# A change to a kernel

A Trainium2 kernel in raw Bass. Each change is traced through the code before it is run; then its result is given, and at the end why.

## The inputs

From the reference program:

~~~python
kernel_name = 'mk_gnn_ffn_d1_gnn_r8_7fe556'
~~~

The reference program's inputs, by name, type and shape:

~~~text
x: float32 [6250, 512]
src: int32 [106250]
dst: int32 [106250]
L0_gnn_W_self: float32 [512, 512]
L0_gnn_b_self: float32 [512]
L0_gnn_W_neigh: float32 [512, 512]
L0_gnn_gamma: float32 [512]
L0_gnn_beta: float32 [512]
L0_gnn_alpha: float32 []
L0_ffn_w_gate: float32 [1408, 512]
L0_ffn_w_up: float32 [1408, 512]
L0_ffn_w_down: float32 [512, 1408]
~~~

## The kernel

This version passes the check below. Parts that the changes do not touch are left out, as marked.

~~~python
from contextlib import ExitStack
import numpy as np
import concourse.bass as bass
from concourse import mybir
ALU = mybir.AluOpType
ACT = mybir.ActivationFunctionType
F32 = mybir.dt.float32
F16 = mybir.dt.float16
I32 = mybir.dt.int32
AX = mybir.AxisListType
RMAX = bass.bass_isa.ReduceOp.max
P = 128
EPS = 1e-5
XSCALE = 1024.0
RSQRT_GUESS = float(0x5F1FFFF9 - (1 << 31))
RSQRT_FIRST, RSQRT_GAIN = 2.38924456, 0.703952253
EXPONENT_BITS = 0x7F800000
TWICE_BIAS_BITS = float(0x7F000000)
STEPS = 18
PER_LOAD = 3
LOADS = STEPS // PER_LOAD
TICKS = 18
BIG = float(1 << 17)
FAR = 20000.0
def after(eng, s, n):
    if n > 0:
        eng.wait_ge(s, n)
def build(nc, x, src, dst, W_self, b_self, W_neigh, gamma, beta, alpha, w_gate, w_up, w_down, out):
    N, D = x.shape
    E = src.shape[0]
    FFN = w_gate.shape[0]
    KT = D // P
    FT = FFN // P
    NG = FT * KT
    BLOCKS = -(-N // P)
    LAST = N - (BLOCKS - 1) * P
    PASS = STEPS * P
    EP = 125
    SEG = 17
    EROW = E // EP
    NSEG = EROW // SEG
    assert EP * NSEG * SEG == E
    GROUP = 7
    GROUPS = BLOCKS // GROUP
    assert GROUP * GROUPS == BLOCKS
    SIZE = [1] + [4] * 12
    FIRST = [sum(SIZE[:c]) for c in range(len(SIZE))]
    CHUNKS = len(SIZE)
    assert sum(SIZE) == BLOCKS
    WIDTH = [min(N - f * P, n * P) for f, n in zip(FIRST, SIZE)]
    CHUNK_OF = [c for c in range(CHUNKS) for _ in range(SIZE[c])]
    HELD_X, HELD_Y = 8, KT
    HELD = HELD_X + HELD_Y + FT
    HELD_BLOCKS = [7, 10, 12, 15, 18, 20, 23, 26, 28, 31, 34, 36] + list(range(BLOCKS - FT, BLOCKS))
    assert len(HELD_BLOCKS) == HELD
    NTH_HELD = {b: d for d, b in enumerate(HELD_BLOCKS)}
    LATER = [b for b in range(BLOCKS) if b not in NTH_HELD]
    NTH_LATER = {b: n for n, b in enumerate(LATER)}
    LATER_AT = [3, 6, 9, 12]
    HELD_IN = [6, 5, 4, 4, 4]
    HELD_FIRST = 5
    assert sum(HELD_IN) == HELD and HELD_BLOCKS[0] >= len(HELD_IN) + 2
    HELD_AT = {}
    d = 0
    for t, count in enumerate(HELD_IN):
        quarters = [(d + q // KT, q % KT) for q in range(count * KT)]
        ahead = HELD_FIRST * KT if t == 0 else 0
        HELD_AT[t, -1] = quarters[:ahead]
        for n, quarter in enumerate(quarters[ahead:]):
            HELD_AT.setdefault((t, 2 + n * 16 // len(quarters[ahead:])), []).append(quarter)
        d += count
    LANES = 6
    FROM_LANES = 5
    GROUPS_OF = {"up": KT, "down": FT, "own": KT, "out": 1}
    XJR, X1R = 2, 12
    sums_left = [(c, kind, i, w) for c in range(CHUNKS)
                 for kind, n in (("up", FT), ("down", 2)) for i in range(n) for w in range(2)]
    own_left = [b for b in LATER if b >= FROM_LANES]
    FSTEPS, BEFORE, in_bank, turn = [], {}, [None] * LANES, 0
    AT = {}
    PACE, EVEN = 38.0, 35.0
    pos, own_free, outs_left = 5.12, [0] * (FROM_LANES + XJR), []
    while sums_left or outs_left or any(in_bank):
        turn += 1
        for bank_of in range(LANES):
            if turn < bank_of:
                continue
            held_sums, g = in_bank[bank_of] or (None, 0)
# ... lines 89 to 103 left out
                    continue
                if held_sums:
                    BEFORE[job] = held_sums
                held_sums, g = job, 0
            c, kind, i, w = held_sums
            if c and (kind, i, g, w) == ("up", 0, 0, 0):
                pos = max(pos, FIRST[c] + SIZE[c] + 1 + 19.2 / TICKS, 7.1)
            t, k = int(pos), int((pos - int(pos)) * TICKS)
            AT.setdefault((t, k), []).append(len(FSTEPS))
            FSTEPS.append((c, kind, i, g, w, bank_of))
            in_bank[bank_of] = (held_sums, g + 1)
            if (kind, g) == ("own", KT - 1):
                own_free[NTH_LATER[i] + XJR] = pos + 0.25
            pos += (2 if kind == "own" else 1 if kind == "out" else 0.58 if c == 0 else SIZE[c] / 4) / (PACE if t < BLOCKS - FT else EVEN)
    assert not own_left
    SID = {key[:5]: s for s, key in enumerate(FSTEPS)}
    NSTEPS = len(FSTEPS)
    TAKES = {}
    for s, (c, kind, i, g, w, bank_of) in enumerate(FSTEPS):
        if kind == "down":
            TAKES.setdefault((c, g), s)
    for t in range(2, BLOCKS + 2):
        c = CHUNK_OF[t - 2]
        ups_of = [[at for at, steps in AT.items() for s in steps if FSTEPS[s][0] == n and FSTEPS[s][1] == "up"] for n in (c - 2, c)]
        assert c < 2 or max(ups_of[0]) < (t, 12), (t, max(ups_of[0]))
        assert min(ups_of[1]) >= (t + 1, 1), (t, min(ups_of[1]))
    SLOT_OF = {s: t for (t, k), steps in AT.items() for s in steps}
    AGG_AT = [[] for _ in range(TICKS)]
    for j in range(STEPS):
        AGG_AT[2 + j * (TICKS - 2) // STEPS].append(j)
    def is_last(kind, g):
        return kind == "own" or g == GROUPS_OF[kind] - 1
    BY_VECTOR, NTH = {}, {}
    counts, products = [0, 0], 0
    for s, (c, kind, i, g, w, bank_of) in enumerate(FSTEPS):
# ... lines 139 to 143 left out
    HIGH_AT = {SID[c, "up", f, KT - 1, 1] + 3: (c, f) for c in range(CHUNKS) for f in range(FT)}
    ends = [SID[c, "up", f, KT - 1, 1] for c in range(CHUNKS) for f in range(FT)]
    LOW_AT = {a + min(6, b - a - 1): divmod(u, FT) for u, (a, b) in enumerate(zip(ends, ends[2:] + [NSTEPS + 6] * 2))}
    DN_NTH = {key: n + 1 for n, key in enumerate(sorted(
# ... lines 148 to 151 left out
    LAST_DOWN = [max(SID[c, "down", i, FT - 1, w] for i in range(2) for w in range(2)) for c in range(CHUNKS)]
    assert len(HIGH_AT) == len(LOW_AT) == CHUNKS * FT and max(LOW_AT) < NSTEPS
    assert all(b - a > 3 for a, b in zip(ends, ends[2:]))
    AT_OF = {s: at for at, steps in AT.items() for s in steps}
# ... lines 156 to 161 left out
    TURN_AT, ADD_TICK = {}, {}
# ... lines 163 to 171 left out
    OUT_SID = {i: s for s, (c, kind, i, g, w, bank_of) in enumerate(FSTEPS) if kind == "out"}
    assert list(OUT_SID) == list(range(FIRST[-1], BLOCKS))
    ADD_AT = {}
# ... lines 175 to 177 left out
    SLOTS = max(AT)[0] + 1
    def last_use_of_x1T(c):
        return max(SID[c, "up", i, KT - 1, w] for i in range(FT) for w in range(2)) + 1
    def last_use_of_hT(c, f):
        return max(SID[c, "down", i, f, w] for i in range(2) for w in range(2)) + 1
    RANGES_FROM = 9
    LOAD_AHEAD = 19
    TILE_AT, TURN_TILE_AT = {}, {}
# ... lines 186 to 193 left out
    TILE_BLOCK = {n: at for at, tiles in TILE_AT.items() for n in tiles}
    PIECES = [(0, 0, 16), (0, 16, 28), (0, 28, NG)] + [(1, lo, min(lo + 8, NG)) for lo in range(0, NG, 8)] + [
        (2, FT * i, FT * i + FT) for i in range(KT)]
    PIECE_AT = {}
# ... lines 198 to 202 left out
    table = nc.dram_tensor("node_table", (BLOCKS * P, 2 * D), F16, kind="Internal").ap()
    own_rows = nc.dram_tensor("own_rows", ((BLOCKS + 1) * P, D), F32, kind="Internal").ap()
    BIAS = BLOCKS * P
    xnt_rows = nc.dram_tensor("xnt_rows", (BLOCKS * P, D), F32, kind="Internal").ap()
    src_pad = nc.dram_tensor("src_pad", (E + PASS,), I32, kind="Internal").ap()
    dst_pad = nc.dram_tensor("dst_pad", (E + PASS,), F32, kind="Internal").ap()
    with ExitStack() as ctx:
        def sb(name, shape, dt):
            return ctx.enter_context(nc.sbuf_tensor(name, shape, dt))
        def bank(name):
            return ctx.enter_context(nc.psum_tensor(name, [P, 512], F32))
        def sem(name):
            return ctx.enter_context(nc.semaphore(name))
        rows = sb("rows", [P, STEPS, 2 * D], F16)
        tern = sb("tern", [P, 3, NG, P], F16)
        x1T = sb("x1T", [P, 2, 2, KT, 512], F16)
# ... lines 219 to 221 left out
        x1 = sb("x1", [P, X1R, D], F32)
        work = sb("work", [P, 6, D], F32)
        HSR = 3
# ... lines 225 to 276 left out
        XLAST = rows32[:, 2 * GROUP]
# ... lines 278 to 285 left out
        hsxflat = hsx[:, :, :].rearrange("p a b -> p (a b)").bitcast(F16)
        wcmp = hsxflat[:, 0:4 * D].rearrange("p (n s g k) -> p n s g k", n=2, s=2, g=KT)
        absolutes = hsxflat[:, 7 * D:8 * D].rearrange("p (g k) -> p g k", g=KT)
        WTR = 3
        wtern = hsxflat[:, 4 * D:7 * D].rearrange("p (n g k) -> p n g k", n=WTR, g=KT)
        work16 = work[:, :, :].rearrange("p a b -> p (a b)").bitcast(F16).rearrange("p (a b) -> p a b", b=2 * D)
        YR = 5
        ystage = [work16[:, i] for i in range(3)] + [hsxflat[:, i * D:(i + 2) * D] for i in (8, 10)]
        XTR = 6
        xnT_ring = [tile.rearrange("p (k n) -> p k n", k=KT) for i in range(3) for tile in (work[:, 3 + i], rows32[:, 15 + i])]
        held = [x1Tflat.bitcast(F32)[:, i * D:(i + 1) * D].rearrange("p (k n) -> p k n", k=KT) for i in range(HELD_X)]
        held += [yT[:, i, :].rearrange("p (k n) -> p k n", k=KT) for i in range(HELD_Y)]
        held += [hflat.bitcast(F32)[:, i * D:(i + 1) * D].rearrange("p (k n) -> p k n", k=KT) for i in range(FT)]
        def xb(i):
            return XLAST if i == BLOCKS - 1 else xgroup[(i // GROUP) % 3][:, i % GROUP]
        def xnT(i):
            return held[NTH_HELD[i]] if i in NTH_HELD else xnT_ring[NTH_LATER[i] % XTR]
# ... lines 303 to 307 left out
        YB = LANES
# ... lines 309 to 312 left out
        def nth_out(b):
            return (b % 2, b // 2) if b < BLOCKS - 2 else (2 + b % 2, 0)
        HSDR = 4
        hsd = [acc[:, i // 2, i % 2] for i in range(HSDR)]
        LOADED = [(0, 1), (1, 2), (2, 4), (4, 7)] + [(GROUP * g, GROUP * g + GROUP) for g in range(1, GROUPS)]
        STAT = LOADED
        ld_x = [sem(f"ld_x{g}") for g in range(len(LOADED))]
        ld_xlast, ld_dst, ld_pads, ld_const, ld_neigh, ld_self = (
            sem(n) for n in ("ld_xlast", "ld_dst", "ld_pads", "ld_const", "ld_neigh", "ld_self"))
        ld_w = [sem(f"ld_w{q}") for q in range(len(PIECES))]
        st_y = [sem(f"st_y{i}") for i in range(YR)]
        st_xt = [sem(f"st_xt{i}") for i in range(XTR)]
        st_bias = sem("st_bias")
        pool_c, pool_w, pool_rng, pool_max, pool_tern = (
            sem(n) for n in ("pool_c", "pool_w", "pool_rng", "pool_max", "pool_tern"))
        v_pro, v_stat, v_wmax, v_osc, v_ylo = (
            sem(n) for n in ("v_pro", "v_stat", "v_wmax", "v_osc", "v_ylo"))
# ... lines 330 to 334 left out
        ld_x1T = sem("ld_x1T")
# ... lines 336 to 343 left out
        v_dl, v_hot, v_degs, v_inv, v_h0, v_chain, v_t2, v_xx, v_x1, v_n1, v_lo1, v_hsd, v_own = (
            sem(n) for n in ("v_dl", "v_hot", "v_degs", "v_inv", "v_h0", "v_chain", "v_t2", "v_xx", "v_x1", "v_n1", "v_lo1", "v_hsd",
                             "v_own"))
        p_used, p_deg, p_sd, p_own, p_ff, p_t4 = (
            sem(n) for n in ("p_used", "p_deg", "p_sd", "p_own", "p_ff", "p_t4"))
        a_xx, a_neg, a_x1s, a_hi1, a_scaled, a_silu, a_hi, a_dn = (
            sem(n) for n in ("a_xx", "a_neg", "a_x1s", "a_hi1", "a_scaled", "a_silu", "a_hi", "a_dn"))
# ... lines 351 to 354 left out
        def out_bank(b):
            return f_ps[FSTEPS[OUT_SID[b]][5]] if b in OUT_SID else side_ps
        EARLY = len(HELD_IN)
        def sums(b):
            return f_ps[0] if b < EARLY and b % 2 else agg_ps
        def held_bank(d):
            return f_ps[(2 + d) % 4] if d < HELD_FIRST else f_ps[2 + d % 2]
        def halves(b):
            return hsx[:, (b + 1) % HSR, 0:D].bitcast(F16).rearrange("p (a d) -> p a d", a=2)
        def turned_used(eng, b):
            if b < FROM_LANES:
                eng.wait_ge(p_own, NTH_LATER[b] + 1)
            else:
                eng.wait_ge(p_ff, SID[CHUNK_OF[b], "own", b, KT - 1, 0] + 1)
        def ups(c, f):
            return c * FT + f
        block_ctx = ctx.enter_context(nc.Block())
        @block_ctx.sync
        def _(sp):
            def load_x(g):
                lo, hi = LOADED[g]
                buf = xgroup[(lo // GROUP) % 3][:, lo % GROUP:lo % GROUP + hi - lo]
                sp.dma_start(buf, x[lo * P:hi * P, :].rearrange("(t p) d -> p t d", p=P)).then_inc(ld_x[g], 16)
            def load_block(b):
                sp.wait_ge(a_xn, b - 3 * GROUP + 1)
                sp.dma_start(xb(b), x[b * P:(b + 1) * P, :]).then_inc(ld_x[b // GROUP + 3], 16)
            by_tile = [w.rearrange("(i p) (g k) -> p i g k", p=P, k=P) for w in (w_gate, w_up, w_down)]
            def load_piece(q):
                w, lo, hi = PIECES[q]
                if w:
                    sp.wait_ge(v_cmp, (w - 1) * FT + (hi - 1) // KT + 1)
                groups = KT if w < 2 else FT
                sp.dma_start(wstage[:, lo:hi].rearrange("p (i g) k -> p i g k", g=groups),
                             by_tile[w][:, lo // groups:hi // groups]).then_inc(ld_w[q], 16)
# ... lines 389 to 395 left out
            def load_edges(b):
                if b >= 2:
                    sp.wait_ge(gathered[LOADS - 1], (b - 1) * 16 * PER_LOAD)
                    sp.wait_ge(v_dl, b - 1)
                at = sp.value_load(rangei[0:1, b:b + 1], min_val=0, max_val=E)
                sp.dma_start(idx[:, b % 2, :], src_pad[bass.ds(at, PASS)].rearrange("(p e) -> p e", p=P)).then_inc(
                    ld_idx[b % 2], 16)
                sp.dma_start(dstv[:, b % 2, :], dst_pad[bass.ds(at, PASS)].rearrange("(p e) -> p e", p=P)).then_inc(
                    ld_dv[b % 2], 16)
# ... lines 405 to 433 left out
            def store_table(i):
                sp.wait_ge(a_yhi, i + 1)
                sp.wait_ge(v_ylo, i + 1)
                sp.dma_start(table[i * P:(i + 1) * P, :], ystage[i % YR]).then_inc(st_y[i % YR], 16)
            def turn_weights(n):
                w, i = divmod(n, FT)
                sp.wait_ge(pool_tern, n + 1)
                if n == FT:
                    sp.wait_ge(v_rng, 1)
                sp.dma_start_transpose(tern[:, w, i * KT:(i + 1) * KT, :], wtern[:, n % WTR].rearrange("p g k -> p (g k)")).then_inc(
                    ld_tern[n % WTR], 16)
            def store_turned(i):
                n = NTH_LATER[i]
                sp.wait_ge(a_xnT, i + 1)
                sp.dma_start(xnt_rows[i * P:(i + 1) * P, :], xnT(i).rearrange("p k n -> p (k n)")).then_inc(st_xt[n % XTR], 16)
# ... lines 449 to 464 left out
            for i in range(XTR):
                sp.wait_ge(st_xt[i], 16 * len(range(i, len(LATER), XTR)))
            sp.wait_ge(st_bias, 16)
            for i in range(WTR):
                sp.wait_ge(ld_tern[i], 16 * len(range(i, 3 * FT, WTR)))
            def overflow():
                passes, blocks_ = sp.alloc_register("sp_passes"), sp.alloc_register("sp_blocks")
# ... lines 472 to 496 left out
                            sp.sem_inc(sp_turn, 1)
                            sp.reg_add(blocks_, blocks_, 1)
            overflow()
            def begun(b):
                at = sp.value_load(rangei[0:1, 3 * BLOCKS + 1 + b:3 * BLOCKS + 2 + b], min_val=0, max_val=BIAS)
                return own_rows[bass.ds(at, P), :]
            def turn_x1(b, part):
                c = CHUNK_OF[b]
                n = (b - FIRST[c]) * P
                if part == 0:
                    sp.wait_ge(a_hi1, b + 1)
                    if c >= 2:
                        sp.wait_ge(p_ff, last_use_of_x1T(c - 2))
                    elif b == 0:
                        sp.wait_ge(p_sd, HELD_X)
                else:
                    sp.wait_ge(v_lo1, b + 1)
                sp.dma_start_transpose(x1T[:, c % 2, part, :, n:n + P], halves(b)[:, part]).then_inc(ld_x1T, 16)
            def load_own(b):
                if b >= HSR:
                    sp.wait_ge(v_x1, b - HSR + 1)
                if b >= 4:
                    sp.wait_ge(ld_x1T, 32 * (b - 3))
                n = LAST if b == BLOCKS - 1 else P
                sp.dma_start(hsx[:, b % HSR, 0:D], own_rows[b * P:(b + 1) * P, :] if b in NTH_HELD else begun(b)).then_inc(
                    ld_own[b % HSR], 16)
                sp.dma_start(hsx[0:n, b % HSR, D:], x[b * P:b * P + n, :]).then_inc(ld_own[b % HSR], 16)
            def load_turned(b):
                n = NTH_LATER[b]
                if n >= XJR:
                    turned_used(sp, LATER[n - XJR])
                sp.dma_start(xj[:, n % XJR].rearrange("p k n -> p (k n)"), xnt_rows[b * P:(b + 1) * P, :]).then_inc(
                    ld_xj[n % XJR], 16)
            def load_held(d):
                after(sp, st_hsd[d % HSDR], 16 * (d // HSDR))
                sp.dma_start(hsd[d % HSDR], begun(HELD_BLOCKS[d])).then_inc(ld_hsd[d % HSDR], 16)
            def store_held(d):
                sp.wait_ge(v_hsd, d + 1)
                b = HELD_BLOCKS[d]
                sp.dma_start(own_rows[b * P:(b + 1) * P, :], hsd[d % HSDR]).then_inc(st_hsd[d % HSDR], 16)
            def next_held(d):
                store_held(d)
                if d >= 1 and d + HSDR - 1 < HELD:
                    load_held(d + HSDR - 1)
            def store_out(b):
                sp.wait_ge(v_out, b + 1)
                n = LAST if b == BLOCKS - 1 else P
                sp.dma_start(out[b * P:b * P + n, :], outb[nth_out(b)[0]][0:n]).then_inc(st_out[nth_out(b)[0]], 16)
# ... lines 545 to 551 left out
            for t in range(SLOTS):
# ... lines 553 to 555 left out
                if t == len(HELD_IN):
                    for i in range(HSDR):
                        sp.wait_ge(st_hsd[i], 16 * len(range(i, HELD, HSDR)))
                for k in range(TICKS):
                    for d, quarter in HELD_AT.get((t, k), ()):
# ... lines 561 to 564 left out
                    for s in AT.get((t, k), ()):
                        c, kind, i, g, w, bank_of = FSTEPS[s]
                        if (kind, g) == ("own", KT - 1) and NTH_LATER[i] + XJR < len(LATER):
                            load_turned(LATER[NTH_LATER[i] + XJR])
                        for b in ADD_AT.get(s, ()):
                            store_out(b)
                    for part in range(2):
                        if k == 9 + 2 * part and 0 <= t - 2 < BLOCKS:
                            turn_x1(t - 2, part)
                    if k == 12 and t + 2 < BLOCKS:
                        load_edges(t + 2)
                    if k == 16 and t + 2 < BLOCKS:
                        load_own(t + 2)
                    if (t, k) in ADD_TICK:
                        store_out(ADD_TICK[t, k])
# ... lines 580 to 583 left out
        def _(pool):
# ... lines 585 to 603 left out
            def tern_tile(n):
                pool.wait_ge(v_cmp, n + 1)
                if n >= WTR:
                    pool.wait_ge(ld_tern[n % WTR], 16 * (n // WTR))
                pool.tensor_tensor(wtern[:, n % WTR], wcmp[:, n % 2, 0], wcmp[:, n % 2, 1], ALU.subtract).then_inc(pool_tern, 1)
# ... lines 609 to 620 left out
            for i in range(YR):
                pool.wait_ge(st_y[i], 16 * len(range(i, BLOCKS, YR)))
            for i in range(XTR):
                pool.wait_ge(st_xt[i], 16 * len(range(i, len(LATER), XTR)))
            def gather_load(of, load, s):
                for j in range(load * PER_LOAD, (load + 1) * PER_LOAD):
                    pool.indirect_dma_start(
                        out=rows[:, j, :], out_offset=None, in_=table[:, :],
                        in_offset=bass.IndirectOffsetOnAxis(ap=of[:, j:j + 1], axis=0)).then_inc(s, 16)
# ... lines 630 to 656 left out
        def _(pe):
            pe.sem_inc(o_used, 1)
            pe.wait_ge(pool_c, 4)
            def turn0(i):
                pe.wait_ge(a_xn, i + 1)
                after(pe, a_xnT, i - 1)
                for k in range(KT):
                    mm = pe.transpose(t_ps[i % 2][:, k * P:(k + 1) * P], xn[i % 3][:, k * P:(k + 1) * P], identf[:, :])
                mm.then_inc(p_t0, 1)
            def product(to, turned_rows, weight, k):
                return pe.matmul(to[:, :], turned_rows[:, k, :], weight[:, k, :], start=(k == 0), stop=(k == KT - 1),
                                 skip_group_check=True)
# ... lines 669 to 718 left out
            def weights_turned():
                for i in range(WTR):
                    pe.wait_ge(ld_tern[i], 16 * len(range(i, 3 * FT, WTR)))
            pe.wait_ge(v_rngi, 1)
            overflow()
            def degree(b):
                pe.wait_ge(v_degs, 3 * (b + 1))
                after(pe, v_inv, b)
                after(pe, v_out, turned_back[0])
                pe.matmul(side_ps[:, 0:1], degs[:, :], ones[:, 0:1], start=True, stop=True).then_inc(p_deg, 1)
            def sum_step(b, j):
                agg = sums(b)
                if j == 0:
                    pe.wait_ge(v_hot, b + 1)
                    after(pe, v_h0, b - 1 if b < EARLY else b)
                    if b == 1:
                        pe.wait_ge(v_hsd, HELD_FIRST)
                if j % PER_LOAD == 0:
                    pe.wait_ge(gathered[j // PER_LOAD], (b + 1) * 16 * PER_LOAD)
# ... lines 738 to 743 left out
            def held_part(d, k):
                if k == 0:
                    if d < KT:
                        n = max(i for i in range(BLOCKS) if f_ps[i % YB] is held_bank(d))
                        pe.wait_ge(a_yhi, n + 1)
                        pe.wait_ge(v_ylo, n + 1)
                    after(pe, v_hsd, d - 1)
                mm = product(held_bank(d), held[d], wself, k)
                if k == KT - 1:
                    mm.then_inc(p_sd, 1)
            def own_part(b, k):
                n = NTH_LATER[b]
                if k == 0:
                    after(pe, v_own, n)
                    pe.wait_ge(ld_xj[n % XJR], 16 * (n // XJR + 1))
                mm = product(own_ps, xj[:, n % XJR], wself, k)
                if k == KT - 1:
                    mm.then_inc(p_own, 1)
            turned_back = [0]
            def turn_out(b, degrees):
# ... lines 764 to 773 left out
                for k in range(KT):
                    mm = pe.transpose(out_bank(b)[:, k * P:(k + 1) * P], yT[:, k, t * P:(t + 1) * P], identf[:, :])
                mm.then_inc(p_t4 if c < CHUNKS - 1 else p_ff, 1)
            def step(s):
                if s == 0:
                    weights_turned()
                c, kind, i, g, w, bank_of = FSTEPS[s]
                width = WIDTH[c]
                to = f_ps[bank_of][:, 0:width]
                up = kind == "up"
                if kind == "own" and g:
                    product(f_ps[bank_of], xj[:, NTH_LATER[i] % XJR], wself, g).then_inc(p_ff, 1)
                    return
                if g:
                    before = SID[c, kind, i, g - 1, w]
                    if BY_VECTOR[before]:
                        pe.wait_ge(v_scaled, NTH[before])
                    else:
                        pe.wait_ge(a_scaled, NTH[before])
                elif (c, kind, i, w) not in BEFORE:
                    pe.wait_ge(v_hsd, HELD)
                    pe.wait_ge(v_h0, EARLY)
                    if bank_of == LANES - 1:
                        pe.wait_ge(v_own, FROM_LANES)
                else:
                    pc, pkind, pi, pw = BEFORE[c, kind, i, w]
                    if pkind == "own":
                        pe.wait_ge(v_own, NTH_LATER[pi] + 1)
                    elif pkind == "out":
                        pe.wait_ge(v_out, pi + 1)
                    elif pkind == "down":
                        if kind != "out":
                            pe.wait_ge(a_dn, DN_NTH[pc, pi, pw])
                    elif pw == 0:
                        pe.wait_ge(a_silu, ups(pc, pi) + 1)
                    else:
                        pe.wait_ge(v_h, ups(pc, pi) + 1)
                if kind == "out":
                    turn_out(i, BLOCKS)
                    return
                if kind == "own":
                    pe.wait_ge(ld_xj[NTH_LATER[i] % XJR], 16 * (NTH_LATER[i] // XJR + 1))
                    product(f_ps[bank_of], xj[:, NTH_LATER[i] % XJR], wself, g).then_inc(p_ff, 1)
                    return
                if up:
                    if g == 0 and w == 0 and i == 0:
                        last = FIRST[c] + SIZE[c]
                        pe.wait_ge(ld_x1T, 32 * last)
                    lhs = tern[:, w, i * KT + g, :]
                    parts = [x1T[:, c % 2, part, g, 0:width] for part in range(2)]
                else:
                    if s == TAKES[c, g]:
                        pe.wait_ge(v_hlo, ups(c, g) + 1)
                    lhs = tern[:, 2, (2 * i + w) * FT + g, :]
                    parts = [hT[:, part, g, 0:width] for part in range(2)]
                pe.matmul(to, lhs, parts[0], start=g == 0, stop=False, skip_group_check=True)
                pe.matmul(to, lhs, parts[1], start=False, stop=True, skip_group_check=True).then_inc(p_ff, 1)
            pe.wait_ge(v_scl, 1)
            pe.wait_ge(ld_self, 16 * KT)
# ... lines 833 to 852 left out
        def _(act):
            def stat_group(i):
                return next(g for g, (lo, hi) in enumerate(STAT) if i < hi)
            def normalised(i):
                act.wait_ge(v_stat, stat_group(i) + 1)
                after(act, p_t0, i - 2)
                act.activation(xn[i % 3], xb(i), ACT.Identity, bias=nmr[:, i:i + 1], scale=rstd[:, i:i + 1]).then_inc(a_xn, 1)
            def turned(i):
                act.wait_ge(p_t0, i + 1)
                if i in NTH_LATER:
                    n = NTH_LATER[i]
                    if n >= XTR:
                        act.wait_ge(p_y, LATER[n - XTR] + 1)
                        act.wait_ge(st_xt[n % XTR], 16 * (n // XTR))
                elif NTH_HELD[i] >= HELD_X + HELD_Y:
                    act.wait_ge(v_cmp, 2 * FT + NTH_HELD[i] - HELD_X - HELD_Y + 1)
                act.activation(xnT(i).rearrange("p k n -> p (k n)"), t_ps[i % 2][:, :], ACT.Copy).then_inc(a_xnT, 1)
            def y_high(i):
                act.wait_ge(p_y, i + 1)
                after(act, st_y[i % YR], 16 * (i // YR))
                if i == 0:
                    act.wait_ge(v_osc, 1)
                act.activation(ystage[i % YR][:, 0:D], y_ps[i % YB][:, :], ACT.Copy, scale=osc[:, 0:1]).then_inc(a_yhi, 1)
            def add_absolutes(n):
                w, i = divmod(n, FT)
                lo, hi = i * KT, (i + 1) * KT
                for q, (of, first, last) in enumerate(PIECES):
                    if of == w and first < hi and lo < last:
                        act.wait_ge(ld_w[q], 16)
                after(act, a_abs, n)
                for g in range(lo, hi):
                    ins = act.activation(absolutes[:, g - lo], wstage[:, g, :], ACT.Abs, accum_out=scl[:, w, g:g + 1])
                ins.then_inc(a_abs, 1)
# ... lines 886 to 900 left out
            def step(s):
                c, kind, i, g, w, bank_of = FSTEPS[s]
                width = WIDTH[c]
                ps = f_ps[bank_of][:, 0:width]
                up = kind == "up"
                j = i * KT + g if up else (2 * i + w) * FT + g
                if not is_last(kind, g):
                    if not BY_VECTOR[s]:
                        act.wait_ge(p_ff, s + 1)
                        act.activation(ps, ps, ACT.Copy, scale=ratio[:, w if up else 2, j:j + 1]).then_inc(a_scaled, 1)
                elif up and w == 0:
                    u = ups(c, i)
                    act.wait_ge(p_ff, s + 1)
                    after(act, v_h, u - 1)
                    if u == 0:
                        for n in range(HSDR):
                            act.wait_ge(st_hsd[n], 16 * len(range(n, HELD, HSDR)))
                    act.activation(acc[:, 0, u % 2, 0:width], ps, ACT.Silu, scale=scl[:, 0, j:j + 1]).then_inc(a_silu, 1)
                elif kind == "down" and not (c == CHUNKS - 1 and w):
                    act.wait_ge(p_ff, s + 1)
                    after(act, p_t4, FIRST[c])
                    act.activation(yT[:, 2 * i + w, 0:width], ps, ACT.Copy, scale=scl[:, 2, j:j + 1]).then_inc(a_dn, 1)
                if s in HIGH_AT:
                    hc, f = HIGH_AT[s]
                    u, width = ups(hc, f), WIDTH[hc]
                    act.wait_ge(v_h, u + 1)
                    if hc:
                        act.wait_ge(p_ff, last_use_of_hT(hc - 1, f))
                    else:
                        act.wait_ge(p_sd, HELD)
                    act.activation(hT[:, 0, f, 0:width], acc[:, 1, u % 2, 0:width], ACT.Copy).then_inc(a_hi, 1)
            def residual(b):
                act.wait_ge(ld_own[b % HSR], 32 * (b // HSR + 1))
                act.activation(hsx[:, b % HSR, D:], hsx[:, b % HSR, D:], ACT.Identity, bias=nmr[:, b:b + 1],
                               scale=rstd1[:, b:b + 1]).then_inc(a_xx, 1)
            def slope(b):
                act.wait_ge(v_t2, b + 1)
                after(act, v_xx, b)
                act.activation(neg, t2, ACT.Relu, scale=-1.0).then_inc(a_neg, 1)
            def norm_x1(b):
                act.wait_ge(v_n1, b + 1)
                after(act, v_lo1, b)
                act.activation(x1s, x1[:, b % X1R], ACT.Identity, bias=nmn[:, 0:1], scale=rsn[:, 1:2]).then_inc(a_x1s, 1)
            def high_x1(b):
                act.wait_ge(a_x1s, b + 1)
                act.wait_ge(v_h0, min(b + 2, BLOCKS))
                act.activation(halves(b)[:, 0], x1s, ACT.Copy, scale=XSCALE).then_inc(a_hi1, 1)
            for t in range(SLOTS):
                for k in range(TICKS):
                    for s in AT.get((t, k), ()):
                        step(s)
                    if k == 4 and t < BLOCKS:
                        residual(t)
                    if k == 7 and 0 <= t - 2 < BLOCKS:
                        norm_x1(t - 2)
                    if k == 9 and 0 <= t - 1 < BLOCKS:
                        slope(t - 1)
                    if k == 8 and 0 <= t - 2 < BLOCKS:
                        high_x1(t - 2)
        @block_ctx.vector
        def _(dve):
            dve.sem_inc(o_sum, 1)
            linked = [0]
            def link(ins):
                ins.then_inc(v_pro, 1)
                linked[0] += 1
                dve.wait_ge(v_pro, linked[0])
            def block_stats(b):
                src_ = xb(b)
                link(dve.bn_stats(st6p[:, :], src_))
                link(dve.bn_aggr(mv[:, b, :], st6p[:, :]))
            def group_scales(lo, hi):
# ... lines 973 to 985 left out
                dve.scalar_tensor_tensor(out=nmr[:, lo:hi], in0=mv[:, lo:hi, 0], scalar=-1.0, in1=y, op0=ALU.mult,
                                         op1=ALU.mult).then_inc(v_stat, 1)
            def largest_weight():
                dve.wait_ge(ld_neigh, 16)
                dve.tensor_reduce(wmax[:, 0:1], wneigh.rearrange("p k d -> p (k d)"), AX.X, ALU.max,
                                  apply_absolute_value=True).then_inc(v_wmax, 1)
            def table_scale():
                dve.wait_ge(pool_w, 1)
                link(dve.tensor_scalar(fsc[:, 0, :], wmaxa[:, :], 1e-30, None, ALU.max))
                link(dve.reciprocal(fsc[:, 1, :], fsc[:, 0, :]))
                link(dve.tensor_scalar(fsc[:, 2, :].bitcast(I32), fsc[:, 1, :].bitcast(I32), EXPONENT_BITS, None, ALU.bitwise_and))
                link(dve.tensor_scalar(osc[:, :], fsc[:, 2, :], 2.0 ** 6, None, ALU.mult))
                dve.sem_inc(v_osc, 1)
            def y_low(i):
                dve.wait_ge(a_yhi, i + 1)
                dve.scalar_tensor_tensor(out=ystage[i % YR][:, D:2 * D], in0=y_ps[i % YB][:, :], scalar=osc[:, 0:1],
                                         in1=ystage[i % YR][:, 0:D], op0=ALU.mult, op1=ALU.subtract).then_inc(v_ylo, 1)
            def over_blocks(v):
                return v[0:EP, None, :].broadcast_to((EP, BLOCKS, NSEG))
            def over_segs(v):
                return v[0:EP, :, None].broadcast_to((EP, BLOCKS, NSEG))
# ... lines 1007 to 1050 left out
            def compare_tile(n):
                w, i = divmod(n, FT)
                lo, hi = i * KT, (i + 1) * KT
                tile, scale = wstage[:, lo:hi, :], scl[:, w, lo:hi]
                dve.wait_ge(a_abs, n + 1)
                link(dve.tensor_scalar(scale, scale, 1.0 / P, EPS, ALU.mult, ALU.add))
                after(dve, pool_tern, n - 1)
                over = scale[:, :, None].broadcast_to((P, KT, P))
                dve.scalar_tensor_tensor(out=wcmp[:, n % 2, 0], in0=over, scalar=0.5, in1=tile, op0=ALU.mult, op1=ALU.is_lt)
                dve.scalar_tensor_tensor(out=wcmp[:, n % 2, 1], in0=over, scalar=-0.5, in1=tile, op0=ALU.mult,
                                         op1=ALU.is_gt).then_inc(v_cmp, 1)
            def largest_scales():
                dve.tensor_reduce(fmax[:, 0:1], scl[:, 0, :], AX.X, ALU.max)
                dve.tensor_reduce(fmax[:, 1:2], scl[:, 1, :], AX.X, ALU.max).then_inc(v_fmax, 1)
            def hidden_scale():
                dve.wait_ge(pool_max, 1)
# ... lines 1067 to 1077 left out
            def one_hot(b):
                dve.wait_ge(ld_dv[b % 2], 16 * (b // 2 + 1))
                after(dve, v_hot, b)
                dve.tensor_scalar(dstl[:, :], dstv[:, b % 2, :], base_m[:, b:b + 1], None, ALU.subtract).then_inc(v_dl, 1)
                dve.wait_ge(v_dl, b + 1)
                after(dve, p_used, (b - 1) * LOADS)
                dve.tensor_tensor(hot[:, b % 2, :, :], dstl[:, None, :].broadcast_to((P, P, STEPS)), node_j[:, :, :],
                                  ALU.is_equal).then_inc(v_hot, 1)
            def count_edges(b):
                dve.wait_ge(v_hot, b + 1)
                after(dve, p_deg, b)
                for lo, hi in ((0, 44), (44, 88), (88, P)):
                    with nc.allow_low_precision(reason="whole numbers up to STEPS"):
                        dve.tensor_reduce(degs[:, lo:hi], hot[:, b % 2, lo:hi, :], AX.X, ALU.add).then_inc(v_degs, 1)
                    yield
            for b in range(2):
                dve.wait_ge(ld_x[b], 16)
                block_stats(b)
                group_scales(b, b + 1)
            dve.wait_ge(ld_x[2], 16)
            block_stats(2)
            block_stats(3)
            group_scales(2, 4)
            largest_weight()
            dve.wait_ge(ld_x[3], 16)
            for b in range(4, GROUP):
                block_stats(b)
            group_scales(4, GROUP)
            table_scale()
            done = GROUP
            for i in range(BLOCKS):
                upto = min(i + 11, GROUP + 2 * (i + 1), BLOCKS)
                for b in range(done, upto):
                    if b == BLOCKS - 1:
                        dve.wait_ge(ld_xlast, 16)
                    elif b >= 3 * GROUP:
                        dve.wait_ge(ld_x[b // GROUP + 3], 16 * (b % GROUP + 1))
                    elif b % GROUP == 0:
                        dve.wait_ge(ld_x[b // GROUP + 3], 16)
                    block_stats(b)
                    if b % GROUP == GROUP - 1:
                        group_scales(b - GROUP + 1, b + 1)
                done = upto
# ... lines 1121 to 1139 left out
            def overflow():
# ... lines 1141 to 1144 left out
                with dve.If(any_ > 0):
                    with dve.Fori(0, BLOCKS) as b:
                        beyond = dve.value_load(rangei[0:1, bass.ds(b + 2 * BLOCKS, 1)], min_val=0, max_val=E)
                        with dve.If(beyond > 0):
# ... lines 1149 to 1159 left out
                            dve.wait_ge(o_agg, m + 1)
                            dve.tensor_scalar(inv[:, 0:1], own_ps[:, 0:1], 1.0, osc[:, 0:1], ALU.max, ALU.mult).then_inc(o_inv, 1)
                            dve.wait_ge(o_inv, m * 2 + 1)
                            dve.reciprocal(inv[:, 1:2], inv[:, 0:1]).then_inc(o_inv, 1)
# ... lines 1164 to 1169 left out
            def chain(ins):
                ins.then_inc(v_chain, 1)
                chained[0] += 1
            def chain_done():
                after(dve, v_chain, chained[0])
            def degree_ratio(b):
                dve.wait_ge(p_deg, b + 1)
                after(dve, v_h0, b - 1)
                chain_done()
                chain(dve.tensor_scalar(inv[:, 2:3], side_ps[:, 0:1], 1.0, osc[:, 0:1], ALU.max, ALU.mult))
                chain_done()
                dve.reciprocal(inv[:, b % 2:b % 2 + 1], inv[:, 2:3]).then_inc(v_inv, 1)
            def held_own(d):
                dve.wait_ge(p_sd, d + 1)
                dve.wait_ge(ld_hsd[d % HSDR], 16 * (d // HSDR + 1))
                dve.tensor_tensor(hsd[d % HSDR], held_bank(d)[:, :], hsd[d % HSDR], ALU.add).then_inc(v_hsd, 1)
            def add_own(b):
                turned_used(dve, b)
                dve.wait_ge(ld_own[b % HSR], 32 * (b // HSR + 1))
                own_ = hsx[:, b % HSR, 0:D]
                in_bank_ = own_ps if b < FROM_LANES else f_ps[FSTEPS[SID[CHUNK_OF[b], "own", b, 0, 0]][5]]
                dve.tensor_tensor(own_, in_bank_[:, :], own_, ALU.add).then_inc(v_own, 1)
            def add_out(b):
                i, n = nth_out(b)
                if b in OUT_SID:
                    dve.wait_ge(p_ff, OUT_SID[b] + 1)
                else:
                    dve.wait_ge(p_t4, b + 1)
                after(dve, st_out[i], 16 * n)
                dve.tensor_tensor(outb[i], out_bank(b)[:, :], x1[:, b % X1R], ALU.add).then_inc(v_out, 1)
            def step(s):
                c, kind, i, g, w, bank_of = FSTEPS[s]
                width = WIDTH[c]
                ps = f_ps[bank_of][:, 0:width]
                up = kind == "up"
                j = i * KT + g if up else (2 * i + w) * FT + g
                if not is_last(kind, g):
                    if BY_VECTOR[s]:
                        dve.wait_ge(p_ff, s + 1)
                        dve.tensor_scalar(ps, ps, ratio[:, w if up else 2, j:j + 1], None, ALU.mult).then_inc(v_scaled, 1)
                elif up and w == 1:
                    u = ups(c, i)
                    dve.wait_ge(p_ff, s + 1)
                    dve.wait_ge(a_silu, u + 1)
                    after(dve, a_hi, u - 1)
                    after(dve, v_hlo, u - 1)
                    dve.scalar_tensor_tensor(out=acc[:, 1, u % 2, 0:width], in0=ps, scalar=scl[:, 1, j:j + 1],
                                             in1=acc[:, 0, u % 2, 0:width], op0=ALU.mult, op1=ALU.mult).then_inc(v_h, 1)
                elif kind == "down" and c == CHUNKS - 1 and w:
                    dve.wait_ge(p_ff, s + 1)
                    dve.wait_ge(p_t4, FIRST[c])
                    dve.tensor_scalar(yT[:, 2 * i + w, 0:width], ps, scl[:, 2, j:j + 1], None, ALU.mult).then_inc(v_dn, 1)
                if (kind, g) == ("own", KT - 1):
                    add_own(i)
                if s in LOW_AT:
                    lc, f = LOW_AT[s]
                    u, width = ups(lc, f), WIDTH[lc]
                    dve.wait_ge(a_hi, u + 1)
                    dve.tensor_tensor(hT[:, 1, f, 0:width], acc[:, 1, u % 2, 0:width], hT[:, 0, f, 0:width],
                                      ALU.subtract).then_inc(v_hlo, 1)
            def low_x1(b):
                dve.wait_ge(a_hi1, b + 1)
                dve.scalar_tensor_tensor(out=halves(b)[:, 1], in0=x1s, scalar=XSCALE, in1=halves(b)[:, 0], op0=ALU.mult,
                                         op1=ALU.subtract).then_inc(v_lo1, 1)
# ... lines 1234 to 1320 left out
            for t in range(SLOTS):
# ... lines 1322 to 1324 left out
                part = norms(t)
                for k in range(TICKS):
                    for s in AT.get((t, k), ()):
                        step(s)
                        for b in ADD_AT.get(s, ()):
                            add_out(b)
                    if k == 10 and 0 <= t - 2 < BLOCKS:
                        low_x1(t - 2)
                    if (t, k) in ADD_TICK:
                        add_out(ADD_TICK[t, k])
                    next(part, None)
                    if k == 9 and 0 < t < BLOCKS:
                        degree_ratio(t)
                    if k == 16 and t in NTH_LATER and t < FROM_LANES:
                        add_own(t)
                    for d, quarter in HELD_AT.get((t, k), ()):
                        if quarter == KT - 1:
                            held_own(d)
                for _ in part:
                    pass
_INS = ["x", "src", "dst", "L0_gnn_W_self", "L0_gnn_b_self", "L0_gnn_W_neigh", "L0_gnn_gamma", "L0_gnn_beta",
        "L0_gnn_alpha", "L0_ffn_w_gate", "L0_ffn_w_up", "L0_ffn_w_down"]
def kernel(**inputs):
# ... lines 1348 to 1351 left out
    for name in _INS:
# ... lines 1353 to 1356 left out
        args.append(nc.dram_tensor(f"in_{name}", a.shape, mybir.dt.from_np(a.dtype), kind="ExternalInput").ap())
    shape = np.shape(inputs["x"])
    args.append(nc.dram_tensor("out_nodes", shape, F32, kind="ExternalOutput").ap())
# ... lines 1360 to 1363 left out
~~~

## The check

Each version is built for the chip and then run in the instruction-level simulator with its race detector on. The run must end, and the outputs must be finite and agree with the reference within bounds. A version can fail by a data race, a semaphore race, a deadlock, NaN or inf, wrong values, a read of memory that it has not written, or a refusal by the build. The simulator fills memory that was never written with NaN and refuses most reads of bytes that still belong to an earlier tile.

## Change 1, to the kernel above

~~~diff
--- before.py
+++ after.py
@@ -66,8 +66,11 @@
         quarters = [(d + q // KT, q % KT) for q in range(count * KT)]
         ahead = HELD_FIRST * KT if t == 0 else 0
         HELD_AT[t, -1] = quarters[:ahead]
-        for n, quarter in enumerate(quarters[ahead:]):
-            HELD_AT.setdefault((t, 2 + n * 16 // len(quarters[ahead:])), []).append(quarter)
+        rest = quarters[ahead:]
+        if t == 1:
+            HELD_AT[t, 0], rest = rest[:KT], rest[KT:]
+        for n, quarter in enumerate(rest):
+            HELD_AT.setdefault((t, 2 + n * 16 // len(rest)), []).append(quarter)
         d += count
     LANES = 6
     FROM_LANES = 5
@@ -79,7 +82,8 @@
     FSTEPS, BEFORE, in_bank, turn = [], {}, [None] * LANES, 0
     AT = {}
     PACE, EVEN = 38.0, 35.0
-    pos, own_free, outs_left = 5.12, [0] * (FROM_LANES + XJR), []
+    READY_TICKS = {BLOCKS // 5: 20.8, CHUNKS - 1: 16.2}
+    pos, own_free, outs_left = 5.12, [0] * (FROM_LANES + XJR - 1) + [5.6], []
     while sums_left or outs_left or any(in_bank):
         turn += 1
         for bank_of in range(LANES):
@@ -107,7 +111,7 @@
                 held_sums, g = job, 0
             c, kind, i, w = held_sums
             if c and (kind, i, g, w) == ("up", 0, 0, 0):
-                pos = max(pos, FIRST[c] + SIZE[c] + 1 + 19.2 / TICKS, 7.1)
+                pos = max(pos, FIRST[c] + SIZE[c] + 1 + READY_TICKS.get(c, 19.2) / TICKS, 7.1)
             t, k = int(pos), int((pos - int(pos)) * TICKS)
             AT.setdefault((t, k), []).append(len(FSTEPS))
             FSTEPS.append((c, kind, i, g, w, bank_of))
@@ -126,8 +130,10 @@
         c = CHUNK_OF[t - 2]
         ups_of = [[at for at, steps in AT.items() for s in steps if FSTEPS[s][0] == n and FSTEPS[s][1] == "up"] for n in (c - 2, c)]
         assert c < 2 or max(ups_of[0]) < (t, 12), (t, max(ups_of[0]))
-        assert min(ups_of[1]) >= (t + 1, 1), (t, min(ups_of[1]))
+        assert min(ups_of[1]) >= ((t + 1, 1) if t < BLOCKS + 1 else (t, 16)), (t, min(ups_of[1]))
     SLOT_OF = {s: t for (t, k), steps in AT.items() for s in steps}
+    def norm_tick(t):
+        return 7 if t < BLOCKS + 1 else 4
     AGG_AT = [[] for _ in range(TICKS)]
     for j in range(STEPS):
         AGG_AT[2 + j * (TICKS - 2) // STEPS].append(j)
@@ -289,8 +295,8 @@
         WTR = 3
         wtern = hsxflat[:, 4 * D:7 * D].rearrange("p (n g k) -> p n g k", n=WTR, g=KT)
         work16 = work[:, :, :].rearrange("p a b -> p (a b)").bitcast(F16).rearrange("p (a b) -> p a b", b=2 * D)
-        YR = 5
-        ystage = [work16[:, i] for i in range(3)] + [hsxflat[:, i * D:(i + 2) * D] for i in (8, 10)]
+        YR = 6
+        ystage = [work16[:, i] for i in range(3)] + [hsxflat[:, i * D:(i + 2) * D] for i in (8, 10)] + [x1[:, X1R - 1].bitcast(F16)]
         XTR = 6
         xnT_ring = [tile.rearrange("p (k n) -> p k n", k=KT) for i in range(3) for tile in (work[:, 3 + i], rows32[:, 15 + i])]
         held = [x1Tflat.bitcast(F32)[:, i * D:(i + 1) * D].rearrange("p (k n) -> p k n", k=KT) for i in range(HELD_X)]
@@ -316,7 +322,9 @@
         hsd = [acc[:, i // 2, i % 2] for i in range(HSDR)]
         LOADED = [(0, 1), (1, 2), (2, 4), (4, 7)] + [(GROUP * g, GROUP * g + GROUP) for g in range(1, GROUPS)]
         STAT = LOADED
-        ld_x = [sem(f"ld_x{g}") for g in range(len(LOADED))]
+        ld_x = [sem(f"ld_x{g}") for g in range(6)]
+        ROWS_R = 14
+        ld_row = [sem(f"ld_row{i}") for i in range(ROWS_R)]
         ld_xlast, ld_dst, ld_pads, ld_const, ld_neigh, ld_self = (
             sem(n) for n in ("ld_xlast", "ld_dst", "ld_pads", "ld_const", "ld_neigh", "ld_self"))
         ld_w = [sem(f"ld_w{q}") for q in range(len(PIECES))]
@@ -377,7 +385,9 @@
                 sp.dma_start(buf, x[lo * P:hi * P, :].rearrange("(t p) d -> p t d", p=P)).then_inc(ld_x[g], 16)
             def load_block(b):
                 sp.wait_ge(a_xn, b - 3 * GROUP + 1)
-                sp.dma_start(xb(b), x[b * P:(b + 1) * P, :]).then_inc(ld_x[b // GROUP + 3], 16)
+                if b >= 3 * GROUP + ROWS_R:
+                    sp.wait_ge(v_stat, (b - ROWS_R) // GROUP + 4)
+                sp.dma_start(xb(b), x[b * P:(b + 1) * P, :]).then_inc(ld_row[(b - 3 * GROUP) % ROWS_R], 16)
             by_tile = [w.rearrange("(i p) (g k) -> p i g k", p=P, k=P) for w in (w_gate, w_up, w_down)]
             def load_piece(q):
                 w, lo, hi = PIECES[q]
@@ -500,23 +510,22 @@
             def begun(b):
                 at = sp.value_load(rangei[0:1, 3 * BLOCKS + 1 + b:3 * BLOCKS + 2 + b], min_val=0, max_val=BIAS)
                 return own_rows[bass.ds(at, P), :]
-            def turn_x1(b, part):
+            def turn_x1(b):
                 c = CHUNK_OF[b]
                 n = (b - FIRST[c]) * P
-                if part == 0:
-                    sp.wait_ge(a_hi1, b + 1)
-                    if c >= 2:
-                        sp.wait_ge(p_ff, last_use_of_x1T(c - 2))
-                    elif b == 0:
-                        sp.wait_ge(p_sd, HELD_X)
-                else:
-                    sp.wait_ge(v_lo1, b + 1)
-                sp.dma_start_transpose(x1T[:, c % 2, part, :, n:n + P], halves(b)[:, part]).then_inc(ld_x1T, 16)
+                if c >= 2:
+                    sp.wait_ge(p_ff, last_use_of_x1T(c - 2))
+                elif b == 0:
+                    sp.wait_ge(p_sd, HELD_X)
+                sp.wait_ge(a_hi1, b + 1)
+                sp.wait_ge(v_lo1, b + 1)
+                sp.dma_start_transpose(x1T[:, c % 2].rearrange("p a k n -> p (a k) n")[:, :, n:n + P],
+                                       halves(b).rearrange("p a d -> p (a d)")).then_inc(ld_x1T, 16)
             def load_own(b):
                 if b >= HSR:
                     sp.wait_ge(v_x1, b - HSR + 1)
                 if b >= 4:
-                    sp.wait_ge(ld_x1T, 32 * (b - 3))
+                    sp.wait_ge(ld_x1T, 16 * (b - 3))
                 n = LAST if b == BLOCKS - 1 else P
                 sp.dma_start(hsx[:, b % HSR, 0:D], own_rows[b * P:(b + 1) * P, :] if b in NTH_HELD else begun(b)).then_inc(
                     ld_own[b % HSR], 16)
@@ -568,9 +577,8 @@
                             load_turned(LATER[NTH_LATER[i] + XJR])
                         for b in ADD_AT.get(s, ()):
                             store_out(b)
-                    for part in range(2):
-                        if k == 9 + 2 * part and 0 <= t - 2 < BLOCKS:
-                            turn_x1(t - 2, part)
+                    if k == norm_tick(t) + 4 and 0 <= t - 2 < BLOCKS:
+                        turn_x1(t - 2)
                     if k == 12 and t + 2 < BLOCKS:
                         load_edges(t + 2)
                     if k == 16 and t + 2 < BLOCKS:
@@ -791,8 +799,9 @@
                     else:
                         pe.wait_ge(a_scaled, NTH[before])
                 elif (c, kind, i, w) not in BEFORE:
-                    pe.wait_ge(v_hsd, HELD)
-                    pe.wait_ge(v_h0, EARLY)
+                    pe.wait_ge(v_hsd, HELD if bank_of in (2, 3) else HELD_FIRST)
+                    if bank_of == 0:
+                        pe.wait_ge(v_h0, EARLY - EARLY % 2)
                     if bank_of == LANES - 1:
                         pe.wait_ge(v_own, FROM_LANES)
                 else:
@@ -818,7 +827,7 @@
                 if up:
                     if g == 0 and w == 0 and i == 0:
                         last = FIRST[c] + SIZE[c]
-                        pe.wait_ge(ld_x1T, 32 * last)
+                        pe.wait_ge(ld_x1T, 16 * last)
                     lhs = tern[:, w, i * KT + g, :]
                     parts = [x1T[:, c % 2, part, g, 0:width] for part in range(2)]
                 else:
@@ -951,11 +960,11 @@
                         step(s)
                     if k == 4 and t < BLOCKS:
                         residual(t)
-                    if k == 7 and 0 <= t - 2 < BLOCKS:
+                    if k == norm_tick(t) and 0 <= t - 2 < BLOCKS:
                         norm_x1(t - 2)
                     if k == 9 and 0 <= t - 1 < BLOCKS:
                         slope(t - 1)
-                    if k == 8 and 0 <= t - 2 < BLOCKS:
+                    if k == norm_tick(t) + 1 and 0 <= t - 2 < BLOCKS:
                         high_x1(t - 2)
         @block_ctx.vector
         def _(dve):
@@ -1106,12 +1115,12 @@
             table_scale()
             done = GROUP
             for i in range(BLOCKS):
-                upto = min(i + 11, GROUP + 2 * (i + 1), BLOCKS)
+                upto = min(i + 14, GROUP + 2 * (i + 1), BLOCKS)
                 for b in range(done, upto):
                     if b == BLOCKS - 1:
                         dve.wait_ge(ld_xlast, 16)
                     elif b >= 3 * GROUP:
-                        dve.wait_ge(ld_x[b // GROUP + 3], 16 * (b % GROUP + 1))
+                        dve.wait_ge(ld_row[(b - 3 * GROUP) % ROWS_R], 16 * ((b - 3 * GROUP) // ROWS_R + 1))
                     elif b % GROUP == 0:
                         dve.wait_ge(ld_x[b // GROUP + 3], 16)
                     block_stats(b)
@@ -1328,11 +1337,13 @@
                         step(s)
                         for b in ADD_AT.get(s, ()):
                             add_out(b)
-                    if k == 10 and 0 <= t - 2 < BLOCKS:
+                    if k == norm_tick(t) + 3 and 0 <= t - 2 < BLOCKS:
                         low_x1(t - 2)
                     if (t, k) in ADD_TICK:
                         add_out(ADD_TICK[t, k])
                     next(part, None)
+                    if t == BLOCKS + 1:
+                        next(part, None)
                     if k == 9 and 0 < t < BLOCKS:
                         degree_ratio(t)
                     if k == 16 and t in NTH_LATER and t < FROM_LANES:
~~~

### Trace

1. The diff, in order.
- `HELD_AT` for t=1: one held block moves to tick 0.
- `READY_TICKS`, and last entry of `own_free` 5.6: generated FFN schedule, tables `AT`, `FSTEPS`.
- Assert relaxed for t=50; `norm_tick` is 7, and 4 at t=50.
- `YR` 6: a sixth `ystage`, `x1[:, 11]` as fp16; `st_y` gains one semaphore.
- `ld_x` has 6 entries; 14 `ld_row` are new; `load_block` gains a `v_stat` wait.
- `turn_x1`: one transpose per block; `ld_x1T` counts 16 per block in `load_own` and PE `step`.
- PE first use of a bank: weaker waits on `v_hsd`, `v_h0`.
- ACT and DVE ticks follow `norm_tick`; stats look ahead `i + 14`; `norms` is advanced twice per tick at t=50.

2. Constants. `SIZE` gives BLOCKS = 49. `HELD_IN` sums to 23 = 8 + KT + FT. Here D=512 and KT=4, and FT=11 and NG=44.

3. Held parts. t=0 has 24 quarters, 20 at tick -1 and d=5 at ticks 2, 6, 10, 14. t=1 now has d=6 wholly at tick 0, and d=7..10 on ticks 2..17. For t=2..4 `rest` equals `quarters`. Does d=6 at tick 0 starve? `held_part(6,0)` waits `v_hsd >= 5`; its bank is `f_ps[2]`, last used by d=4, so 5 is exact. `held_own(6)` needs `ld_hsd[2] >= 32`, from `load_held(6)` issued by `next_held(3)`, which comes earlier on SP. SP's `store_held(6)` waits `v_hsd >= 7`, which DVE gives at the same tick. `load_held(9)` needs `st_hsd[1] >= 32`, already issued by d=5. SP and DVE read tick 0 through `HELD_AT.get((t, k))`. The PE loop is in left-out lines.

4. `ld_x`. `LOADED` has 10 entries, but the loads of blocks 21 to 47 go through `load_block`, and block 48's uses `ld_xlast`. DVE uses `ld_x[b // GROUP + 3]` only for b=7 (index 4) and b=14 (index 5). Index 5 is the last of 6, so it fits.

5. `ld_row`. Blocks 21..47 are 27 loads over 14 semaphores. Block 21 uses row 0, waits 16; block 35 uses row 0, waits 32; block 47 uses row 12, waits 32. Can two loads share a count in flight? `load_block(35)` waits `v_stat >= 21//7 + 4 = 7`. `v_stat` is 4 after block 6 and g+4 after group g, so 7 means blocks 21..27 were waited for and measured. Block 42 waits 8: group 4, blocks 28..34. Each reuse follows DVE's own wait on the old count.

6. Does that wait form a cycle? Block 27's stats come at i=14 (`upto` 28). `load_block(35)` already waited `a_xn >= 15`, about the same trip. DVE at i=14 needs row loads only up to 27, 8 loads earlier. Reverse direction: DVE at i needs load i+13, which needs `a_xn >= i-7` and, for i=22, `v_stat >= 7`, given at i=14. At i=29 load 42 needs `v_stat` 8, complete with block 34 at i=21. The margins of these two `v_stat` waits are 8 trips. The exact place of `load_block` in SP's queue and of the weight pieces is left out, so a small risk stays.

7. Overwriting `xb(b)`: it holds block b-21, whose ACT read is covered by `a_xn >= b-20`; ACT itself waited `v_stat` for that block, so DVE's read is done too. The deeper lookahead reads only blocks already awaited.

8. `ystage[5]`. `x1[:, 11]` is 512 fp32, hence 1024 fp16, the right shape for `0:D` and `D:2 * D`. ACT's wait `st_y[i % YR]` at 16*(i//6) protects reuse: block 11 waits 16 for block 5. Pool waits all `st_y` totals over `range(i, BLOCKS, YR)` before gathers, so block 11's x1, which depends on gathered sums, follows the last store. Whether another view in the left-out declarations covers slot 11 during the prologue cannot be seen.

9. The merged transpose. The output `x1T[:, c % 2]` as `p (a k) n` has strides KT*512 for a and 512 for k, so they merge; the slice is [128, 8, 128]. The input is [128, 1024] fp16, column (a*4+k)*128+q, which lands at partition q, group a*4+k: the same bytes as two calls. The Trainium skill's DMA page asks for a 2-byte dtype, an SBUF destination, partitions a multiple of 16 and HWDGE; all hold. Sources: ACT's high half under `a_hi1 >= b+1`, DVE's low half under `v_lo1 >= b+1`. Both are awaited.

10. `ld_x1T` counts. At slot t, SP issues block t-2 at tick 11, so t-1 are issued; then `load_own(t+2)` waits `16 * (t+2-3)` = 16(t-1). At t=2: 16, one issued. At t=46: 720 = 16*45. So each transpose lands before the next is issued, and PE's `16 * last` for chunk 11 (720) cannot be met early. Blocks 45..48 follow without such waits, but chunk 12 waits 784 = 16*49, the full total. The skill's warning about DMAs sharing a semaphore is thereby met. The slot overwritten by `load_own(b+4)`, (b+1)%3, is `halves(b)`, and its wait covers it.

11. Could SP block in `turn_x1` on `p_ff`? The assertion keeps chunk c-2's ups below (t,12); at tick 11 SP has already run its `AT` actions of that tick, so nothing those ups need is behind the wait.

12. First bank uses. Bank 0: held d=2 (`v_hsd >= 5` covers) and the sums of b=1, 3; `v_h0 >= 5 - 1 = 4` covers block 3. Bank 1: d=3, covered. Banks 2, 3: full 23. Bank 4: only the table phase; `held_part` waited `v_ylo >= 49` for block 48 in bank 0. Bank 5: `v_own >= 5` remains.

13. Was the old `v_hsd >= 23` guarding SBUF? hT holds held 12..22: ACT waits `p_sd >= HELD` for chunk 0. yT is written after a down step, which follows `v_hlo`, hence that `a_hi`. `acc` as `hsd`: ACT at u=0 waits every `st_hsd`, and DVE's first write waits `a_silu`. x1T: SP waits `p_sd >= 8`. Each has its own guard.

14. The tail. Chunk 12 starts no earlier than 45+4+1+0.9 = 50.9, tick 16, meeting the relaxed assert; t=49 still demands (50,1). At t=50: ACT `norm_x1(48)` at 4, `high_x1` at 5; DVE `low_x1` at 7; SP at 8. Cycle through `v_n1`? The old `low_x1` at tick 10 had 10 `next` calls ahead; now tick 7 has 14. Ten calls finish within tick 4, so ACT blocking at tick 4 needs only DVE work up to tick 4, itself needing ACT steps up to tick 4, issued before `norm_x1`. `high_x1(48)` waits `v_h0 >= 49`; `norms` is left out, but block 48's degree ratio is at slot 48.

15. Chunk 9 starts at 33+4+1+20.8/18 = 39.16. Its 88 up steps must end before (43,12) for chunk 11; at 35 per slot, with other steps between them, they end near 42.7. Its adds start in slot 45, while x1 slot reuse (block 45) comes at slot 46 or later. `own_free` keeps its length of 7.

16. Weighing. No fault is established. The riskiest new access is the sixth `ystage` in x1 slot 11, closed against later use by Pool's `pool.wait_ge(st_y[i], ...)` though its prologue aliases are unseen; next is SP's `v_stat` wait. The forecast is a pass.

Verdict before the run: it passes the check (chance of passing: 80 in 100).

### Result

The version passed the check. It also gave the right result on a Trainium2 chip.

## Why change 1 passed

A near version failed with a semaphore race:

~~~text
SemaphoreRace: DVE (I-19916) waits for semaphore $106 ld_x6 >= 64, which can be met by SP (I-103) (incremented it to 64) and also by SP (I-130) (incremented it to 112): on hardware the wait may pass after either.
~~~

From that version to this one:

~~~diff
--- before.py
+++ after.py
@@ -323,5 +323,7 @@
         LOADED = [(0, 1), (1, 2), (2, 4), (4, 7)] + [(GROUP * g, GROUP * g + GROUP) for g in range(1, GROUPS)]
         STAT = LOADED
-        ld_x = [sem(f"ld_x{g}") for g in range(len(LOADED))]
+        ld_x = [sem(f"ld_x{g}") for g in range(6)]
+        ROWS_R = 14
+        ld_row = [sem(f"ld_row{i}") for i in range(ROWS_R)]
         ld_xlast, ld_dst, ld_pads, ld_const, ld_neigh, ld_self = (
             sem(n) for n in ("ld_xlast", "ld_dst", "ld_pads", "ld_const", "ld_neigh", "ld_self"))
@@ -384,5 +386,7 @@
             def load_block(b):
                 sp.wait_ge(a_xn, b - 3 * GROUP + 1)
-                sp.dma_start(xb(b), x[b * P:(b + 1) * P, :]).then_inc(ld_x[b // GROUP + 3], 16)
+                if b >= 3 * GROUP + ROWS_R:
+                    sp.wait_ge(v_stat, (b - ROWS_R) // GROUP + 4)
+                sp.dma_start(xb(b), x[b * P:(b + 1) * P, :]).then_inc(ld_row[(b - 3 * GROUP) % ROWS_R], 16)
             by_tile = [w.rearrange("(i p) (g k) -> p i g k", p=P, k=P) for w in (w_gate, w_up, w_down)]
             def load_piece(q):
@@ -1117,5 +1121,5 @@
                         dve.wait_ge(ld_xlast, 16)
                     elif b >= 3 * GROUP:
-                        dve.wait_ge(ld_x[b // GROUP + 3], 16 * (b % GROUP + 1))
+                        dve.wait_ge(ld_row[(b - 3 * GROUP) % ROWS_R], 16 * ((b - 3 * GROUP) // ROWS_R + 1))
                     elif b % GROUP == 0:
                         dve.wait_ge(ld_x[b // GROUP + 3], 16)
~~~

Row loads are where it could most easily have broken. In the near version seven loads shared one count: `ld_x[b // GROUP + 3]` is `ld_x6` for blocks 21 to 27, and DVE waited for `16 * (b % GROUP + 1)`. The 64 in the message is block 24's target and 112 is the total after block 27's load. No order placed that later load after DVE's wait or after the loads that the wait counted, so either load could meet it.

The deciding rule comes from the message and from the Trainium skill's DMA page. An increment that a `>=` wait did not count is safe when it is ordered after the wait or after the increments that it counted, and for DMAs in flight together separate semaphores are the page's cure when a wait counts only some of them, because their engines' increments mix.

The passing version gives the 27 loads 14 `ld_row` semaphores. Each is used at most twice, with targets 16 and 32. Reuse is held by `sp.wait_ge(v_stat, (b - ROWS_R) // GROUP + 4)`. Blocks 35 to 41 wait for 7, and blocks 42 to 47 wait for 8. DVE reaches 7 only after measuring 21 to 27 and 8 only after 28 to 34, so the first wait on a row has passed before its second load is issued.

The original kernel passed with the shared count. The printed lines do not show why: SP's prologue order is left out, the diffs do not change it, and the original looked only `i + 11` blocks ahead where the near version looks `i + 14`.

The trace in hindsight. The forecast was right. Step 5 decided it: it asked whether two loads can share a count in flight, and its values 16, 32, 7 and 8 recount correctly. Step 6's cycle check also recounts: load 35 needs `v_stat` 7, given at i=14 and needed at i=22. Step 11 checks tick 11 only, though at t=50 the transpose is at tick 8; chunk 10's ups are long over by then. Step 15's "near 42.7" is a guess that rests partly on left-out schedule lines. Steps 3, 6, 8 and 14 also lean on left-out lines. The pass settles, for this build, the doubts over SP's queue order, aliases of x1 slot 11 and the order inside `norms`; the chip run gave the right result too.

To carry over. When several DMA loads share one semaphore and the consumer waits for intermediate multiples of 16, check that a later load cannot be issued before the earlier wait has passed or the loads that it counts have landed. With a ring of semaphores, check that each reuse waits for proof that the consumer passed its previous wait or that the previous load on that semaphore has landed.
